# A change to a kernel

A Trainium2 kernel in raw Bass. Each change is traced through the code before it is run; then its result is given, and at the end why.

## The inputs

The reference program's inputs, by name, type and shape:

~~~text
L0_attn_x: float32 [32, 256, 128]
L0_attn_qkv_w: float32 [128, 384]
L0_attn_qkv_b: float32 [384]
L0_attn_rq_w: float32 [128, 32]
L0_attn_rq_b: float32 [32]
L0_attn_rkv_w: float32 [128, 64]
L0_attn_rkv_b: float32 [64]
L0_attn_rout_w: float32 [32, 128]
L0_attn_rout_b: float32 [128]
L0_attn_out_w: float32 [128, 128]
L0_attn_out_b: float32 [128]
L0_attn_gl_w: float32 [8, 1]
L0_attn_gr_w: float32 [8, 1]
L0_ffn_weight: float32 [128, 128]
L0_ffn_ln_gamma: float32 [128]
L0_ffn_ln_beta: float32 [128]
L1_attn_W_qkv: float32 [128, 384]
L1_attn_b_qkv: float32 [384]
L1_attn_W_out: float32 [128, 128]
L1_attn_b_out: float32 [128]
L1_attn_w_sur: float32 [128]
L1_attn_b_sur: float32 []
L1_attn_threshold: float32 []
L1_ffn_w1_w: float32 [512, 128]
L1_ffn_w1_s: float32 [512]
L1_ffn_w2_w: float32 [512, 128]
L1_ffn_w2_s: float32 [512]
L1_ffn_h1_w: float32 [512, 512]
L1_ffn_h1_s: float32 [512]
L1_ffn_h2_w: float32 [512, 512]
L1_ffn_h2_s: float32 [512]
L1_ffn_w3_w: float32 [128, 512]
L1_ffn_w3_s: float32 [128]
~~~

## The kernel

This version passes the check below. Parts that the changes do not touch are left out, as marked.

~~~python
from contextlib import ExitStack
import numpy as np
import concourse.bass as bass
from concourse import mybir
F32 = mybir.dt.float32
BF16 = mybir.dt.bfloat16
I32 = mybir.dt.int32
ALU = mybir.AluOpType
ACT = mybir.ActivationFunctionType
AX_X = mybir.AxisListType.X
P = 128
NB, T, D = 32, 256, 128
BLK = T // P
H, HD = 16, 8
HP = H // 2
NLAT, LH, LD = 64, 4, 32
POOL = T // NLAT
HID = 512
HC = HID // P
BANK = 512
# ... lines 21 to 29 left out
SCOLS = H * T + H * P
UNIT = 2 * BANK
UNITS = SCOLS // UNIT
def shape_constants():
    bf = np.dtype("bfloat16")
# ... lines 35 to 38 left out
    own = (k < q)
    first = own | ((q == 0) & (k == 0))
# ... lines 41 to 49 stand in the diff
        chunk = (b * P + q) // POOL
# ... lines 51 to 57 stand in the diff
        sel[MLO + h, h, :] = 1
    for p in range(LH // 2):
# ... lines 60 to 71 left out
class Sequence:
    def __init__(self, t, lag):
        self.t, self.lag = t, lag
    def index(self):
        return self.t - self.lag
class Signal:
    def __init__(self, sem, per=1, step=1, start=0):
        self.sem, self.per, self.step, self.start = sem, per, step, start
    def at(self, s, n=None):
        n = self.per if n is None else n
        each = self.per * self.step
        return s.t * each + (n * self.step + self.start - s.lag * each)
# ... lines 84 to 97 stand in the diff
    def use(self, run, name):
        before = 0
# ... lines 100 to 107 left out
        self.ap, self.full, self.free, self.count = buffer.ap, buffer.full, buffer.free, count
    def wait_free(self, pe):
        pe.wait_ge(self.free, self.count + 1)
    def wait_full(self, eng):
        eng.wait_ge(self.full, self.count + 1)
    def wait_drained(self, eng):
        eng.wait_ge(self.free, self.count + 2)
# ... lines 115 to 117 left out
def build(nc, A, out):
    ctx = ExitStack()
    with ctx:
        def sb(name, shape, dt=F32):
            return ctx.enter_context(nc.sbuf_tensor(name, list(shape), dt))
# ... lines 123 to 125 left out
        def sig(name, per=1, step=1, start=0):
            s = Signal(sem(name), per, step, start)
            if start:
# ... lines 129 to 137 stand in the diff
        w_rq, b_rq = sb("w_rq", [P, LD]), sb("b_rq", [LD, 1])
# ... lines 139 to 148 left out
        h1t, h2t = sb("h1t", [P, HC, HID]), sb("h2t", [P, HC, HID])
        s1, s2, g1, g2 = (sb(n, [P, HC]) for n in ("s1", "s2", "g1", "g2"))
# ... lines 151 to 154 left out
        zc, zs = sb("zc", [P, SCOLS]), sb("zs", [P, SCOLS])
# ... lines 156 to 172 left out
        xn, xf = sb("xn", [P, BLK, D]), sb("xf", [P, BLK, D])
# ... lines 174 to 190 left out
        local, lat = sb("local", [P, BLK, D]), sb("lat", [P, BLK, LD])
# ... lines 192 to 195 left out
        mixed, out_t = gr, sb("out_t", [P, T])
# ... lines 197 to 202 left out
        xn1_t = sb("xn1_t", [P, T])
# ... lines 204 to 208 left out
        emb = sb("emb", [P, BLK, 2 * D])
# ... lines 210 to 231 stand in the diff
            for k, ap in enumerate(aps):
                full, free = sem(f"{name}_full{k}"), sig(f"{name}_free{k}", start=1).sem
# ... lines 234 to 236 left out
        unit = ring("unit", [pu[:, 0, :], pu[:, 1, :]], UNIT_USES)
        misc = ring("misc", [pm[:, 0, :], pm[:, 1, :]], MISC_USES)
        avuse = ring("av", [pav[:, :]], AV_USES)
# ... lines 240 to 249 left out
        xn_ready, xres_ready, xf_ready = sig("xn_ready", start=1), sig("xres_ready", start=1), sig("xf_ready")
# ... lines 251 to 255 left out
        stacked = [sig("stacked0", 3, 16, start=1), sig("stacked1", 3, 16, start=1)]
# ... lines 257 to 261 left out
        var1, rstd1, xn1_ready, x1res_ready = sig("var1"), sig("rstd1"), sig("xn1_ready"), sig("x1res_ready")
        imp_ready, eimp_ready = sig("imp_ready"), sig("eimp_ready")
# ... lines 264 to 271 stand in the diff
        dve_link = {F: sig("dve_first", DVE_LINKS[F]), M: sig("dve_middle", DVE_LINKS[M]), L: sig("dve_last", DVE_LINKS[L]), E: sig("dve_end", DVE_LINKS[E])}
        act_link = {M: sig("act_middle", 2), L: sig("act_last", 1)}
        pool_link = {M: sig("pool_middle", 3)}
        class Links:
# ... lines 276 to 282 left out
                    after(self.eng)
# ... lines 284 to 290 stand in the diff
        def phases(eng, iteration):
            for phase in PHASES:
# ... lines 293 to 302 left out
        for name, dst in (("ident", ident), ("ident_bf", ident_bf), ("win0", win0), ("win1", win1), ("cau0", cau0),
                          ("cau1", cau1), ("winl", winl), ("winl_t", winl_t), ("sel", sel), ("lat_cols", lat_cols), ("lat_rows", lat_rows),
                          ("lat_ones", rv_st)):
# ... lines 306 to 322 left out
        for dst, name in ((s1, "L1_ffn_w1_s"), (s2, "L1_ffn_w2_s"), (g1, "L1_ffn_h1_s"), (g2, "L1_ffn_h2_s")):
            loads.append((dst[:], A[name + "_cols"]))
        x_seq = A["L0_attn_x"].rearrange("b (k p) d -> b p k d", p=P)
        out_seq = out.rearrange("b (k p) d -> b p k d", p=P)
        x_chunk = A["L0_attn_x"].rearrange("b t d -> (b t) d").rearrange("(c n p) d -> c p n d", p=P, n=PRE)
        @block.sync
        def _(sp):
# ... lines 330 to 337 left out
            def stack(layer, s, run):
# ... lines 339 to 350 left out
                if layer == 0 and run.middle is not None:
                    unit(run, f"exp{UNITS - 1}").wait_full(sp)
                    apart(sp)
                if layer == 1 and run.last is not None:
                    unit(run, f"cosh{UNITS - 1}").wait_full(sp)
                    apart(sp)
                half = P // 2
                for e in range(2):
                    sp.dma_start(q_st[layer][e * half:(e + 1) * half, :, e, :],
# ... lines 360 to 378 stand in the diff
            phases(sp, iteration)
            sp.wait_ge(out_done.sem, out_done.at(Sequence(NB - 1, 0)))
        @block.vector
        def _(dve):
# ... lines 383 to 483 left out
            def heads_reduced(u, n, blocks, op, negate):
                heads, width = (8, P) if n < 2 else (4, T)
                h = 8 * n if n < 2 else 4 * (n - 2)
                dst = blocks[0 if n < 2 else 1][:, h:h + heads]
                u.wait_full(dve)
                V.tensor_reduce(out=dst, in_=u.ap.rearrange("p (h k) -> p h k", k=width), axis=AX_X, op=op, negate=negate).then_inc(u.free, 1)
# ... lines 490 to 534 left out
            def gate_logits(m):
                dve.wait_ge(gsum_ready.sem, gsum_ready.at(m))
                V.tensor_reduce(out=glog[:], in_=gl[:].rearrange("p k (h d) -> p (k h) d", d=HD), axis=AX_X, op=ALU.add).then_inc(glog_ready.sem, 1)
            def gate_sigmoid(m):
                dve.wait_ge(gexp_ready.sem, gexp_ready.at(m))
                V.tensor_scalar(gate[:], gexp[:], 0.5, 0.5, ALU.mult, ALU.add).then_inc(gate_ready.sem, 1)
# ... lines 541 to 584 left out
            def spikes(l, link):
                dve.wait_ge(eimp_ready.sem, eimp_ready.at(l))
                link(V.tensor_scalar(eimp[:], eimp[:], 1.0, None, ALU.add))
                link(V.reciprocal(eimp[:], eimp[:]))
                V.tensor_scalar(spike[:], eimp[:], thresh[:], None, ALU.is_gt).then_inc(spike_ready.sem, 1)
# ... lines 590 to 603 left out
            def sum_cosh(l, n):
                c = slice(n * UNIT, (n + 1) * UNIT)
                dve.wait_ge(sqrt_done.sem, sqrt_done.at(l, n + 1))
                V.tensor_tensor(zc[:, c], zc[:, c], zs[:, c], ALU.add).then_inc(sum_done.sem, 1)
            def least_squares(l, link):
                dve.wait_ge(zln_ready.sem, zln_ready.at(l))
                z3 = zd[:].rearrange("p (k h) -> p k h", k=BLK)
                link(V.scalar_tensor_tensor(nmax[1][:], z3, -1.0, z3, ALU.mult, ALU.mult))
                link(V.tensor_copy(nmax2[1][:, :, 0:H], nmax[1][:]))
                V.tensor_tensor(nmax2[1][:, :, MLO:MLO + H], nmax[1][:], nmax2[1][:, :, 0:H], ALU.subtract).then_inc(nmax_ready[1].sem, 1)
            def shift(run, l, n):
                c = slice(n * UNIT, (n + 1) * UNIT)
                dve.wait_ge(sq_done[n % 2].sem, sq_done[n % 2].at(l, n // 2 + 1))
# ... lines 617 to 638 stand in the diff
                    if f and n == 3:
# ... lines 640 to 661 stand in the diff
                    if l:
# ... lines 663 to 667 left out
                if f:
                    split(0, f, link[F])
                if m:
# ... lines 671 to 712 stand in the diff
                for one in link.values():
                    one.end()
            phases(dve, iteration)
        @block.gpsimd
        def _(pool):
            G = nc.gpsimd
            RMAX, RADD = bass.bass_isa.ReduceOp.max, bass.bass_isa.ReduceOp.add
            pool.wait_ge(cols_ready, 1)
            G.partition_all_reduce(wall[:], wcol[:], P, RADD).then_inc(all_ready, 1)
# ... lines 722 to 750 left out
            def gate_products(run, link):
                misc(run, "rem").wait_drained(pool)
                G.tensor_tensor(d4(gr), d4(remote), bc(gate_r[:].unsqueeze(1), [P, BLK * H, HD]), ALU.mult)
                avuse(run, "avT0").wait_drained(pool)
                link(G.tensor_tensor(d4(gl), d4(local), bc(gate_l[:].unsqueeze(1), [P, BLK * H, HD]), ALU.mult))
                G.tensor_tensor(gl[:], gl[:], gr[:], ALU.add).then_inc(gsum_ready.sem, 1)
            def mix(m, link):
# ... lines 758 to 760 left out
                G.tensor_tensor(mixed[:], gr[:], remote[:], ALU.add).then_inc(mixed_ready.sem, 1)
            def square(l, n):
# ... lines 763 to 768 stand in the diff
                c = prob1[:, n * UNIT:(n + 1) * UNIT]
                t = c.rearrange("p (h q) -> p h q", q=T)[:, :, 0:P] if n < 4 else c.rearrange("p (h q) -> p h q", q=P)
# ... lines 771 to 778 stand in the diff
                if l:
                    if e:
# ... lines 781 to 790 stand in the diff
                if f:
                    if m:
                        misc(run, "y0").wait_drained(pool)
                    pool.wait_ge(x_in.sem, x_in.at(f))
                    G.tensor_tensor(xres[:], x[:], bc(b_out0[:].unsqueeze(1), [P, BLK, D]), ALU.add).then_inc(xres_ready.sem, 1)
# ... lines 796 to 808 left out
        def _(act):
            S = nc.scalar
            act.wait_ge(weights_ready, 1)
            LOG_EXP, GELU = "natural_log_exp_and_others", "gelu_and_others"
# ... lines 813 to 831 left out
            def copied(u, dst, src):
                u.wait_full(act)
                S.activation(dst, src, ACT.Copy).then_inc(u.free, 1)
# ... lines 835 to 845 left out
            def importance_exp(run, m):
                if run.last:
                    act.wait_ge(spike_ready.sem, spike_ready.at(run.last))
                act.wait_ge(imp_ready.sem, imp_ready.at(m))
                S.activation(eimp[:], imp[:], ACT.Exp, scale=-1.0).then_inc(eimp_ready.sem, 1)
            def norm_exps(m, link):
                act.wait_ge(mink_ready.sem, mink_ready.at(m))
                link(S.activation(lnw[:], mink[:], ACT.Ln))
                S.activation(rnom[:], lnw[:], ACT.Exp, scale=-0.5)
                link(S.activation(nom[:], lnw[:], ACT.Exp, scale=0.5))
                S.activation(epos[:], nom[:], ACT.Exp)
                S.activation(eneg[:], nom[:], ACT.Exp, scale=-1.0).then_inc(exps_ready.sem, 1)
            def operands1(run, m):
                u = misc(run, "embT")
                u.wait_full(act)
                if run.first:
                    act.wait_ge(parts_ready[0].sem, parts_ready[0].at(run.first))
                S.activation(qk_t[:], u.ap, ACT.Copy).then_inc(u.free, 1)
                u.wait_drained(act)
                hi_part(1, run.first, m)
            def silu(run, l, c):
# ... lines 867 to 890 stand in the diff
                S.activation(zd[:], zmin[:], ACT.Ln).then_inc(zln_ready.sem, 1)
            def log(l, n):
                c = slice(n * UNIT, (n + 1) * UNIT)
                act.wait_ge(sum_done.sem, sum_done.at(l, n + 1))
                S.activation(zs[:, c], zc[:, c], ACT.Ln).then_inc(ln_done.sem, 1)
            def square_log(l, n):
                c = slice(n * UNIT, (n + 1) * UNIT)
                act.wait_ge(ln_done.sem, ln_done.at(l, n + 1))
                S.activation(zs[:, c], zs[:, c], ACT.Square).then_inc(sq_done[1].sem, 1)
            def weights1(run, n):
                c = slice(n * UNIT, (n + 1) * UNIT)
# ... lines 902 to 918 stand in the diff
                    latent_weights(run)
# ... lines 920 to 978 stand in the diff
                    one.end()
            phases(act, iteration)
        @block.tensor
        def _(pe):
            PE = nc.tensor
            pe.wait_ge(weights_ready, 1)
            def scores_by_query(u, layer, n, masks):
# ... lines 986 to 989 left out
                for b in range(2):
                    bank = u.ap[:, b * BANK:(b + 1) * BANK]
                    for s in range(per):
# ... lines 993 to 999 stand in the diff
                for b in range(2):
# ... lines 1001 to 1005 left out
                    for s, hp in enumerate(pairs):
# ... lines 1007 to 1009 left out
                        if shifts:
                            products += [(u.ap[:, o + e * w:o + (e + 1) * w], sel[:, 2 * hp + e, :], m_t[layer][:, queries]) for e in range(2)]
# ... lines 1012 to 1020 stand in the diff
                    for g in range(4):
# ... lines 1022 to 1028 stand in the diff
                    for v in range(4):
                        last = PE.transpose(use_t.ap[:, k * BANK + v * P:k * BANK + (v + 1) * P], o_t[:, v, k * P:(k + 1) * P], ident[:])
                last.then_inc(use_t.full, 1)
            def transposed(u, srcs):
                u.wait_free(pe)
                for n, src in enumerate(srcs):
                    last = PE.transpose(u.ap[:, n * P:(n + 1) * P], src, ident[:])
                last.then_inc(u.full, 1)
            def maxima_t(u, layer, s):
                pe.wait_ge(nmax_ready[layer].sem, nmax_ready[layer].at(s))
                u.wait_free(pe)
                for k in range(BLK):
                    last = PE.transpose(u.ap.bitcast(BF16)[:, k * P:(k + 1) * P], nmax2[layer][:, k, :], ident_bf[:])
                last.then_inc(u.full, 1)
            def project0(run):
                u = misc(run, "qk")
                misc(run, "xT").wait_drained(pe)
                u.wait_free(pe)
                PE.matmul(u.ap[:, 0:T], w_qkv0[:, 0:D], xn_t[:], start=True, stop=True)
                PE.matmul(u.ap[:, T:2 * T], w_qkv0[:, D:2 * D], xn_t[:], start=True, stop=True).then_inc(u.full, 1)
# ... lines 1049 to 1061 left out
            def latent_scores(run, m):
# ... lines 1063 to 1067 left out
                PE.matmul(u.ap, ident_bf[:], winl[:], start=False, stop=True).then_inc(u.full, 1)
            def latent_scores_t(run):
                u = misc(run, "lexp")
                misc(run, "mT").wait_drained(pe)
                u.wait_free(pe)
# ... lines 1073 to 1079 stand in the diff
                misc(run, "lexp").wait_drained(pe)
                pe.wait_ge(rv_ready.sem, rv_ready.at(m))
                for p in range(LH // 2):
                    last = PE.matmul(u.ap[0:2 * LD, 0:T], rv_st[:, p, :], prob_l[:, p, :], start=(p == 0), stop=(p == LH // 2 - 1))
                last.then_inc(u.full, 1)
            def latent_tokens(run):
                misc(run, "lo").wait_drained(pe)
# ... lines 1087 to 1118 left out
            def project1(run, m):
                pe.wait_ge(xn1_ready.sem, xn1_ready.at(m))
                transposed(misc(run, "x1T"), [xn1[:, 0, :], xn1[:, 1, :]])
                misc(run, "x1T").wait_drained(pe)
                for k, name in enumerate(("qkv1a", "qkv1b")):
                    u = misc(run, name)
                    u.wait_free(pe)
                    PE.matmul(u.ap[:, 0:3 * D], xn1_t[:, k * P:(k + 1) * P], w_qkv1[:], start=True, stop=True).then_inc(u.full, 1)
            def feed1(run, c):
                u = misc(run, f"f1_{c}")
# ... lines 1129 to 1137 stand in the diff
                    o = 2 * a + c
                    for k in range(HC):
# ... lines 1140 to 1147 stand in the diff
                    c = slice(k * P, (k + 1) * P)
                    for n in range(HC):
                        last = PE.matmul(u.ap[:, c], hid3[:, n, c], w3t[:, n, :], start=(n == 0), stop=(n == HC - 1))
                last.then_inc(u.full, 1)
            def outputs_t(run):
                avuse(run, "avT1").wait_drained(pe)
                transposed(misc(run, "yT"), [y1[:, 0, :], y1[:, 1, :]])
            def output(run):
                misc(run, "yT").wait_drained(pe)
                u = misc(run, "y1")
                u.wait_free(pe)
                for k in range(BLK):
                    c = slice(k * P, (k + 1) * P)
# ... lines 1161 to 1199 stand in the diff
                    if m:
# ... lines 1201 to 1207 left out
                    if m and n == 5:
# ... lines 1209 to 1248 stand in the diff
       "L0_ffn_ln_beta", "L1_attn_W_qkv", "L1_attn_b_qkv", "L1_attn_W_out", "L1_attn_b_out", "L1_attn_w_sur", "L1_attn_b_sur",
# ... lines 1250 to 1269 left out
~~~

## The check

Each version is built for the chip and then run in the instruction-level simulator with its race detector on. The run must end, and the outputs must be finite and agree with the reference within bounds. A version can fail by a data race, a semaphore race, a deadlock, NaN or inf, wrong values, a read of memory that it has not written, or a refusal by the build. The simulator fills memory that was never written with NaN and refuses most reads of bytes that still belong to an earlier tile.

## Change 1, to the kernel above

~~~diff
--- before.py
+++ after.py
@@ -41,9 +41,9 @@
     prev = (k >= q) & (k >= 1)
     neg = lambda ok: np.where(ok, 0.0, -BIG)
     c["win0"] = np.tile(neg(first), (1, 4)).astype(bf)
-    c["win1"] = np.tile(np.concatenate([neg(prev), neg(own)], 1), (1, 2)).astype(bf)
+    c["win1"] = np.concatenate([neg(prev), neg(own)], 1).astype(bf)
     c["cau0"] = np.tile(-neg(k <= q), (1, 4)).astype(bf)
-    c["cau1"] = np.tile(np.concatenate([np.zeros((P, P)), -neg(k <= q)], 1), (1, 2)).astype(bf)
+    c["cau1"] = np.concatenate([np.zeros((P, P)), -neg(k <= q)], 1).astype(bf)
     lat = np.arange(NLAT)[None, :]
     blocks = []
     for b in range(BLK):
@@ -51,7 +51,7 @@
         blocks.append(np.tile(neg((lat < chunk) | ((chunk == 0) & (lat == 0))), (1, LH)))
     c["winl"] = np.concatenate(blocks, 1).astype(bf)
     ok = (np.arange(P)[:, None] % NLAT) < np.arange(T)[None, :] // POOL
-    c["winl_t"] = np.tile(neg(ok), (1, LH // 2)).astype(bf)
+    c["winl_t"] = neg(ok).astype(bf)
     sel = np.zeros((P, H + LH // 2, P), np.float32)
     for h in range(H):
         sel[h, h, :] = 1
@@ -84,14 +84,22 @@
 class Phase:
     def __init__(self, t0, trips, stages):
         self.t0, self.trips, self.stages = t0, trips, stages
-LAG = {"first": 0, "middle": 1, "last": 2, "end": 3}
-PHASES = [Phase(0, 1, ("first",)), Phase(1, 1, ("first", "middle")), Phase(2, 1, ("first", "middle", "last")),
-          Phase(3, NB - 3, ("first", "middle", "last", "end")),
-          Phase(NB, 1, ("middle", "last", "end")), Phase(NB + 1, 1, ("last", "end")), Phase(NB + 2, 1, ("end",))]
+LAG = {"first": 0, "middle": 1, "last": 2, "end": 3, "out": 4}
+def pipeline_phases():
+    deepest = max(LAG.values())
+    at_work = lambda t: tuple(n for n, lag in LAG.items() if 0 <= t - lag < NB)
+    single = lambda t: Phase(t, 1, at_work(t))
+    head, tail = range(deepest + 1), range(NB, NB + deepest)
+    return [single(t) for t in head] + [Phase(deepest + 1, NB - deepest - 1, tuple(LAG))] + [single(t) for t in tail]
+PHASES = pipeline_phases()
 class Run:
     def __init__(self, phase, t):
         self.phase, self.t = phase, t
-        self.first, self.middle, self.last, self.end = (Sequence(t, LAG[n]) if n in phase.stages else None for n in LAG)
+        self.first, self.middle, self.last, self.end, self.out = (Sequence(t, LAG[n]) if n in phase.stages else None for n in LAG)
+    def before(self):
+        if self.phase.trips > 1:
+            return Run(self.phase, self.t - 1)
+        return next(Run(p, self.t - 1) for p in PHASES if p.t0 <= self.t - 1 < p.t0 + p.trips)
 class Buffer:
     def __init__(self, ap, uses, full, free):
         self.ap, self.uses, self.full, self.free = ap, uses, full, free
@@ -129,9 +137,9 @@
                 ahead.append(s)
             return s
         ident, ident_bf = sb("ident", [P, P]), sb("ident_bf", [P, P], BF16)
-        win0, win1 = sb("win0", [P, BANK], BF16), sb("win1", [P, BANK], BF16)
-        cau0, cau1 = sb("cau0", [P, BANK], BF16), sb("cau1", [P, BANK], BF16)
-        winl, winl_t = sb("winl", [P, BANK], BF16), sb("winl_t", [P, BANK], BF16)
+        win0, win1 = sb("win0", [P, BANK], BF16), sb("win1", [P, T], BF16)
+        cau0, cau1 = sb("cau0", [P, BANK], BF16), sb("cau1", [P, T], BF16)
+        winl, winl_t = sb("winl", [P, BANK], BF16), sb("winl_t", [P, T], BF16)
         sel = sb("sel", [P, H + LH // 2, P], BF16)
         lat_cols, lat_rows = sb("lat_cols", [P, LH // 2, LD]), sb("lat_rows", [LD, LH])
         w_qkv0, b_qk0, b_v0 = sb("w_qkv0", [P, 3 * D]), sb("b_qk0", [P, 2]), sb("b_v0", [P, D])
@@ -210,22 +218,21 @@
         x1res, spike = sb("x1res", [P, BLK, D]), sb("spike", [P, BLK])
         zmin, zsq, zsr, zd = (sb(n, [P, BLK * H]) for n in ("zmin", "zsq", "zsr", "zd"))
         prob1 = zs
-        y1 = sb("y1", [P, BLK, D])
-        hid1, hid2 = sb("hid1", [P, HC, T]), sb("hid2", [P, HC, T])
-        hid3 = hid1
-        xffn, xout = sb("xffn", [P, BLK, D]), sb("xout", [P, BLK, D])
+        y1 = local
+        hid1, hid2, hid3 = (sb(n, [P, HC, T]) for n in ("hid1", "hid2", "hid3"))
+        xatt, xold = sb("xatt", [P, BLK, D]), sb("xold", [P, BLK, D])
         scr = nc.dram_tensor("scr", [2, 2, P, len(SLOTS), T], BF16, kind="Internal").ap()
         pu = ctx.enter_context(nc.psum_tensor("pu", [P, 2, UNIT], F32))
         pav = ctx.enter_context(nc.psum_tensor("pav", [P, 2 * BANK], F32))
         pm = ctx.enter_context(nc.psum_tensor("pm", [P, 2, BANK], F32))
-        F, M, L, E = "first", "middle", "last", "end"
+        F, M, L, E, O = "first", "middle", "last", "end", "out"
         UNIT_USES = ([(M, f"max{n}") for n in range(UNITS)] + [(L, f"min{n}") for n in range(UNITS)]
                      + [use for n in range(UNITS) for use in ((M, f"exp{n}"), (L, f"cosh{n}"))]
                      + [(L, f"sub{n}") for n in range(UNITS)])
-        MISC_USES = [(E, "yT"), (M, "lmax"), (E, "y1"), (M, "mT"), (F, "xT"), (F, "qk"), (M, "lexp"), (M, "lo"), (M, "loT"), (M, "latT"),
-                     (M, "rem"), (L, "f1_0"), (L, "f1_1"), (L, "f1_2"), (L, "f1_3"), (F, "rqkv"), (F, "v"), (L, "f2_0"), (L, "f2_1"),
-                     (M, "mixT"), (M, "y0"), (L, "f3_0"), (M, "x1T"), (M, "qkv1a"), (M, "qkv1b"), (L, "f3_1"), (L, "mT1"), (L, "yffn"),
-                     (M, "embT")]
+        MISC_USES = [(M, "lmax"), (M, "mT"), (F, "xT"), (E, "yT"), (F, "qk"), (E, "y1"), (M, "lexp"), (M, "lo"), (M, "loT"), (M, "latT"),
+                     (M, "rem"), (E, "f2_0"), (E, "f2_1"), (L, "f1_0"), (L, "f1_1"), (L, "f1_2"), (L, "f1_3"), (F, "rqkv"), (F, "v"),
+                     (M, "mixT"), (M, "y0"), (M, "x1T"), (M, "qkv1a"), (M, "qkv1b"), (L, "mT1"), (O, "yffn"),
+                     (E, "f3_0"), (M, "embT"), (E, "f3_1")]
         AV_USES = [(E, "av1"), (E, "avT1"), (M, "av0"), (M, "avT0")]
         def ring(name, aps, uses):
             buffers = []
@@ -264,8 +271,11 @@
         mink_ready, exps_ready, emb_ready = (sig(n) for n in ("mink_ready", "exps_ready", "emb_ready"))
         v1_ready, spike_ready = sig("v1_ready"), sig("spike_ready")
         zmin_ready, zsr_ready, zsum_ready, zln_ready = (sig(n) for n in ("zmin_ready", "zsr_ready", "zsum_ready", "zln_ready"))
-        squared, sqrt_done, sum_done, ln_done, exp1_done, masked1 = (
-            sig(n, UNITS) for n in ("squared", "sqrt_done", "sum_done", "ln_done", "exp1_done", "masked1"))
+        sqrt_done, sum_done, ln_done, exp1_done, masked1 = (
+            sig(n, UNITS) for n in ("sqrt_done", "sum_done", "ln_done", "exp1_done", "masked1"))
+        SQUARED_BY_POOL = (1, 4)
+        squared = [sig("squared_act", UNITS - len(SQUARED_BY_POOL)), sig("squared_pool", len(SQUARED_BY_POOL))]
+        hid2_ready, hid3_ready, xold_ready = sig("hid2_ready"), sig("hid3_ready"), sig("xold_ready")
         sq_done = [sig(f"sq_done{k}", UNITS // 2) for k in range(2)]
         sil_ready = sig("sil_ready", HC)
         out_done = sig("out_done", 1, 16, start=1)
@@ -284,7 +294,7 @@
             def end(self):
                 assert self.n == self.counter.per, (self.counter.sem, self.n)
         def links_of(eng, counters, run):
-            seqs = {F: run.first, M: run.middle, L: run.last, E: run.end}
+            seqs = {F: run.first, M: run.middle, L: run.last, E: run.end, O: run.out}
             return {n: Links(eng, c, seqs[n]) for n, c in counters.items() if seqs[n] is not None}
         def apart(eng):
             eng.sem_inc(passed, 1)
@@ -360,19 +370,19 @@
                                  scr[layer, 0].rearrange("(p e d) s t -> e (d s) p t", e=2, d=HD)[e]).then_inc(stacked[layer].sem, 16)
                 sp.dma_start(k_st[layer][:], scr[layer, 1].rearrange("(p r) s t -> (r s) p t", p=HP)).then_inc(stacked[layer].sem, 16)
             def iteration(run):
-                f, m, e = run.first, run.middle, run.end
+                f, m, o = run.first, run.middle, run.out
                 if f:
                     sp.wait_ge(xn_ready.sem, xn_ready.at(f, 0))
                     apart(sp)
                     sp.wait_ge(xres_ready.sem, xres_ready.at(f, 0))
                     apart(sp)
                     sp.dma_start(x[:], x_seq[bass.ds(f.index(), 1)].rearrange("o p k d -> p (o k) d")).then_inc(x_in.sem, 16)
-                if e:
-                    misc(run, "y1").wait_drained(sp)
-                    apart(sp)
-                    sp.dma_start(out_seq[bass.ds(e.index(), 1)].rearrange("o p k d -> p (o k) d"), xout[:]).then_inc(out_done.sem, 16)
                 if f:
                     stack(0, f, run)
+                if o:
+                    misc(run, "yffn").wait_drained(sp)
+                    apart(sp)
+                    sp.dma_start(out_seq[bass.ds(o.index(), 1)].rearrange("o p k d -> p (o k) d"), xold[:]).then_inc(out_done.sem, 16)
                 if m:
                     stack(1, m, run)
             sp.wait_ge(zeros_set, 2)
@@ -617,22 +627,32 @@
                 u = unit(run, f"sub{n}")
                 u.wait_full(dve)
                 V.tensor_tensor(zc[:, c], zs[:, c], u.ap, ALU.add).then_inc(u.free, 1)
-            def feed_forward_out(run, l):
-                u = misc(run, "yffn")
+            def hidden(run, name, dst, g, a):
+                u = misc(run, f"{name}_{a}")
                 u.wait_full(dve)
-                dve.wait_ge(x1res_ready.sem, x1res_ready.at(l))
-                V.tensor_tensor(xffn[:], u.ap[:, 0:T].rearrange("p (k d) -> p k d", k=BLK), x1res[:], ALU.add).then_inc(u.free, 1)
-            def output(run, e):
+                for c in range(2):
+                    o = 2 * a + c
+                    last = V.tensor_scalar(dst[:, o, :], u.ap[:, c * T:(c + 1) * T], g[:, o:o + 1], None, ALU.mult)
+                last.then_inc(u.free, 1)
+            def attention_out(run, e):
                 u = misc(run, "y1")
                 u.wait_full(dve)
-                dve.wait_ge(out_done.sem, out_done.at(e, 0))
-                V.tensor_tensor(xout[:], u.ap[:, 0:T].rearrange("p (k d) -> p k d", k=BLK), xffn[:], ALU.add).then_inc(u.free, 1)
+                if run.out:
+                    dve.wait_ge(xold_ready.sem, xold_ready.at(run.out))
+                V.tensor_tensor(xatt[:], u.ap[:, 0:T].rearrange("p (k d) -> p k d", k=BLK), x1res[:], ALU.add).then_inc(u.free, 1)
+            def output(run, o):
+                u = misc(run, "yffn")
+                dve.wait_ge(xold_ready.sem, xold_ready.at(o))
+                u.wait_full(dve)
+                V.tensor_tensor(xold[:], u.ap[:, 0:T].rearrange("p (k d) -> p k d", k=BLK), xold[:], ALU.add).then_inc(u.free, 1)
             def iteration(run):
-                f, m, l, e = run.first, run.middle, run.last, run.end
+                f, m, l, e, o = run.first, run.middle, run.last, run.end, run.out
                 link = links_of(dve, dve_link, run)
                 zblocks = [zmin[:, 0:H], zmin[:, H:2 * H]]
                 nblocks = [nmax[0][:, 0, 0:H], nmax[0][:, 1, 0:H]]
                 for n in range(UNITS):
+                    if m:
+                        heads_reduced(unit(run, f"max{n}"), n, nblocks, ALU.max, True)
                     if f and n == 1:
                         dve.wait_ge(x_in.sem, x_in.at(f))
                         moments(st, mv, ve, x, LN_EPS, var0, link[F])
@@ -640,22 +660,21 @@
                         normed(xn, x, mv, rs, rstd0, f).then_inc(xn_ready.sem, 1)
                         dve.wait_ge(xn_ready.sem, xn_ready.at(f))
                         moments(st, mv, ve2, xn, FFN_LN_EPS, var0b, link[F])
-                    if e and n == 4:
-                        head_norm(1, avuse(run, "avT1"), y1, link[E], spike)
-                    if m:
-                        heads_reduced(unit(run, f"max{n}"), n, nblocks, ALU.max, True)
                 if m:
                     latent_maxima(run, m, link[M])
-                if e:
-                    output(run, e)
-                if l:
-                    spikes(l, link[L])
                 if f:
                     normed(xf, xn, mv, rs2, rstd0b, f).then_inc(xf_ready.sem, 1)
-                if l:
-                    for n in range(UNITS):
+                for n in range(UNITS):
+                    if l:
                         heads_reduced(unit(run, f"min{n}"), n, zblocks, ALU.min, False)
+                    if e and n == 1:
+                        head_norm(1, avuse(run, "avT1"), y1, link[E], spike)
+                if l:
                     clamp_minima(run)
+                if e:
+                    attention_out(run, e)
+                if l:
+                    spikes(l, link[L])
                 if f:
                     pool_tokens(run, f, link[F])
                 for n in range(UNITS):
@@ -671,42 +690,60 @@
                     remote_bias(run)
                 if l:
                     sum_minima(l)
-                    for n in range(UNITS):
+                    for n in range(3):
                         sum_cosh(l, n)
+                if e:
+                    hidden(run, "f2", hid2, g1, 0)
+                if l:
+                    sum_cosh(l, 3)
                 if m:
                     head_norm(0, avuse(run, "avT0"), local, link[M])
-                if l:
+                if e:
+                    hidden(run, "f2", hid2, g1, 1)
+                if l:
+                    sum_cosh(l, 4)
+                if m:
+                    gate_logits(m)
+                if l:
+                    sum_cosh(l, 5)
                     for c in range(HC):
                         silu_product(run, l, c)
                 if m:
-                    gate_logits(m)
+                    gate_sigmoid(m)
                 if f:
                     latent_projections(run, f)
                     values0(run, f)
                 if m:
-                    gate_sigmoid(m)
                     layer0_out(run, m)
                 if f:
                     misc(run, "xT").wait_drained(dve)
                     clip_input(f)
                 if m:
                     moments(st1, mv1, ve1, x1, LN_EPS, var1, link[M])
+                if l:
+                    least_squares(l, link[L])
+                if m:
                     normed(xn1, x1, mv1, rs1, rstd1, m).then_inc(xn1_ready.sem, 1)
                     importance(m, link[M])
                     projections1(run, m, link[M])
+                if l:
+                    shift(run, l, 0)
+                if o:
+                    output(run, o)
+                if l:
+                    shift(run, l, 1)
+                if m:
                     sinh_series(m, link[M])
-                if l:
-                    least_squares(l, link[L])
-                    shift(run, l, 0)
-                    shift(run, l, 1)
-                if m:
                     embedding(m, link[M])
-                if l:
-                    feed_forward_out(run, l)
+                if e:
+                    hidden(run, "f3", hid3, g2, 0)
+                if l:
                     shift(run, l, 2)
                     shift(run, l, 3)
                 if m:
                     split(1, m, link[M])
+                if e:
+                    hidden(run, "f3", hid3, g2, 1)
                 if l:
                     shift(run, l, 4)
                     shift(run, l, 5)
@@ -763,6 +800,10 @@
                 c = slice(n * UNIT, (n + 1) * UNIT)
                 pool.wait_ge(ln_done.sem, ln_done.at(l, n + 1))
                 G.tensor_tensor(zs[:, c], zs[:, c], zs[:, c], ALU.mult).then_inc(sq_done[0].sem, 1)
+            def square_cosh(run, l, n):
+                c = slice(n * UNIT, (n + 1) * UNIT)
+                unit(run, f"cosh{n}").wait_drained(pool)
+                G.tensor_tensor(zs[:, c], zc[:, c], zc[:, c], ALU.mult).then_inc(squared[1].sem, 1)
             def causal(l, n):
                 pool.wait_ge(exp1_done.sem, exp1_done.at(l, n + 1))
                 apart(pool)
@@ -771,8 +812,12 @@
                 G.affine_select(out=t, in_=t, compare_op=ALU.is_ge, fill=0.0, base=0, pattern=[[0, 4 if n < 4 else 8], [1, P]],
                                 channel_multiplier=-1).then_inc(masked1.sem, 1)
             def iteration(run):
-                f, m, l, e = run.first, run.middle, run.last, run.end
+                f, m, l, e, o = run.first, run.middle, run.last, run.end, run.out
                 link = links_of(pool, pool_link, run)
+                if o:
+                    pool.wait_ge(out_done.sem, out_done.at(o, 0))
+                    apart(pool)
+                    G.tensor_copy(xold[:], xatt[:]).then_inc(xold_ready.sem, 1)
                 if f:
                     power(rs, ve, var0, rstd0, f)
                     power(rs2, ve2, var0b, rstd0b, f)
@@ -781,10 +826,15 @@
                         avuse(run, "av1").wait_full(pool)
                     apart(pool)
                     G.tensor_copy(v_st[1][:, :, :, 0:HD], v_new[:].rearrange("p k (h d) -> p k h d", d=HD)).then_inc(v1_ready.sem, 1)
+                    if e:
+                        misc(run, "y1").wait_drained(pool)
                     G.tensor_tensor(x1res[:], x1[:], bc(b_out1[:].unsqueeze(1), [P, BLK, D]), ALU.add).then_inc(x1res_ready.sem, 1)
-                if m:
-                    for n in range(UNITS):
+                for n in range(UNITS):
+                    if m:
                         window(run, n)
+                    if l and n in SQUARED_BY_POOL:
+                        square_cosh(run, l, n)
+                if m:
                     window_edge(m)
                     gate_products(run, link[M])
                     mix(m, link[M])
@@ -867,24 +917,22 @@
                 u = misc(run, f"f1_{c}")
                 u.wait_full(act)
                 S.activation(hid1[:, c, :], u.ap[:, 0:T], ACT.Silu, scale=s1[:, c:c + 1]).then_inc(sil_ready.sem, 1)
-            def gelu(run, name, dst, g, a):
-                u = misc(run, f"{name}_{a}")
-                u.wait_full(act)
-                for c in range(2):
-                    o = 2 * a + c
-                    last = S.activation(dst[:, o, :], u.ap[:, c * T:(c + 1) * T], ACT.Gelu, scale=g[:, o:o + 1])
-                last.then_inc(u.free, 1)
+            def gelu(layer, done):
+                flat = layer[:].rearrange("p c t -> p (c t)")
+                S.activation(flat, flat, ACT.Gelu).then_inc(done.sem, 1)
             def square_cosh(run, n):
                 c = slice(n * UNIT, (n + 1) * UNIT)
                 unit(run, f"cosh{n}").wait_drained(act)
-                S.activation(zs[:, c], zc[:, c], ACT.Square).then_inc(squared.sem, 1)
+                S.activation(zs[:, c], zc[:, c], ACT.Square).then_inc(squared[0].sem, 1)
             def minima_root(l, link):
                 act.wait_ge(zmin_ready.sem, zmin_ready.at(l))
                 link(S.activation(zsq[:], zmin[:], ACT.Square))
                 S.activation(zsr[:], zsq[:], ACT.Sqrt, bias=minus1[:]).then_inc(zsr_ready.sem, 1)
             def root(l, n):
                 c = slice(n * UNIT, (n + 1) * UNIT)
-                act.wait_ge(squared.sem, squared.at(l, n + 1))
+                by_pool = n in SQUARED_BY_POOL
+                earlier = sum((k in SQUARED_BY_POOL) == by_pool for k in range(n + 1))
+                act.wait_ge(squared[by_pool].sem, squared[by_pool].at(l, earlier))
                 S.activation(zs[:, c], zs[:, c], ACT.Sqrt, bias=minus1[:]).then_inc(sqrt_done.sem, 1)
             def minima_log(l):
                 act.wait_ge(zsum_ready.sem, zsum_ready.at(l))
@@ -902,17 +950,19 @@
                 unit(run, f"sub{n}").wait_drained(act)
                 S.activation(prob1[:, c], zc[:, c], ACT.Exp, scale=-SCALE).then_inc(exp1_done.sem, 1)
             def iteration(run):
-                f, m, l, e = run.first, run.middle, run.last, run.end
+                f, m, l, e, o = run.first, run.middle, run.last, run.end, run.out
                 link = links_of(act, act_link, run)
                 if e:
                     copied(avuse(run, "av1"), o_t[:].rearrange("p v t -> p (v t)"), pav[:, :])
-                    u = misc(run, "yT")
-                    copied(u, out_t[:], u.ap[:, 0:T])
                 if m:
                     u = misc(run, "mT")
                     copied(u, m_t[0][:], u.ap.bitcast(BF16)[:, 0:T])
                 if f:
                     transposes0(run, f)
+                if e:
+                    u = misc(run, "yT")
+                    copied(u, out_t[:], u.ap[:, 0:T])
+                if f:
                     operands0(run, f)
                 S.preload_act_table_set(LOG_EXP)
                 if m:
@@ -920,59 +970,65 @@
                 for n in range(UNITS + 1):
                     if m and n < UNITS:
                         weights0(run, n)
-                    if l and n:
+                    if l and n and n - 1 not in SQUARED_BY_POOL:
                         square_cosh(run, n - 1)
                 if m:
                     u = misc(run, "latT")
                     copied(u, lat_t[:], u.ap[0:LD, 0:T])
                 if l:
                     minima_root(l, link[L])
-                    for n in range(UNITS):
+                    for n in range(4):
                         root(l, n)
                 if m:
                     copied(avuse(run, "av0"), o_t[:].rearrange("p v t -> p (v t)"), pav[:, :])
+                if l:
+                    root(l, 4)
+                    root(l, 5)
                 if l:
                     for c in range(HC):
                         silu(run, l, c)
                 S.preload_act_table_set(GELU)
                 if m:
                     gate_tanh(m)
-                if l:
-                    gelu(run, "f2", hid2, g1, 0)
-                    gelu(run, "f2", hid2, g1, 1)
+                if o:
+                    misc(run.before(), "f3_0").wait_drained(act)
+                    misc(run.before(), "f3_1").wait_drained(act)
+                    gelu(hid3, hid3_ready)
+                if e:
+                    misc(run, "f2_0").wait_drained(act)
+                    misc(run, "f2_1").wait_drained(act)
+                    gelu(hid2, hid2_ready)
+                S.preload_act_table_set(LOG_EXP)
+                if l:
+                    minima_log(l)
                 if m:
                     u = misc(run, "mixT")
                     copied(u, out_t[:], u.ap[:, 0:T])
                 if l:
-                    gelu(run, "f3", hid3, g2, 0)
-                if m:
-                    u = misc(run, "x1T")
-                    copied(u, xn1_t[:], u.ap[:, 0:T])
-                if l:
-                    gelu(run, "f3", hid3, g2, 1)
-                S.preload_act_table_set(LOG_EXP)
-                if l:
-                    minima_log(l)
                     log(l, 0)
                     log(l, 1)
                     square_log(l, 1)
+                    log(l, 2)
+                if m:
+                    u = misc(run, "x1T")
+                    copied(u, xn1_t[:], u.ap[:, 0:T])
+                if l:
                     u = misc(run, "mT1")
                     copied(u, m_t[1][:], u.ap.bitcast(BF16)[:, 0:T])
-                if m:
-                    importance_exp(run, m)
-                    norm_exps(m, link[M])
-                if l:
-                    log(l, 2)
                     log(l, 3)
                     square_log(l, 3)
                     weights1(run, 0)
+                if m:
+                    importance_exp(run, m)
+                    norm_exps(m, link[M])
+                if l:
                     weights1(run, 1)
-                if m:
-                    operands1(run, m)
-                if l:
                     log(l, 4)
                     log(l, 5)
                     square_log(l, 5)
+                if m:
+                    operands1(run, m)
+                if l:
                     for n in range(2, UNITS):
                         weights1(run, n)
                 for one in link.values():
@@ -993,7 +1049,10 @@
                         h = (8 * n if n < 2 else 4 * (n - 2)) + per * b + s
                         PE.matmul(bank[:, s * width:(s + 1) * width], q_st[layer][:, h // 2, h % 2, q], k_st[layer][:, h // 2, 0:width],
                                   start=(s == 0), stop=False)
-                    last = PE.matmul(bank, ident_bf[:], masks[0 if n < 2 else 1][:], start=False, stop=True)
+                    mask = masks[0 if n < 2 else 1]
+                    wide = mask.shape[1]
+                    for o in range(0, BANK, wide):
+                        last = PE.matmul(bank[:, o:o + wide], ident_bf[:], mask[:], start=False, stop=(o + wide == BANK))
                 last.then_inc(u.full, 1)
             def scores_by_key(u, layer, n, scores, shifts):
                 u.wait_free(pe)
@@ -1012,9 +1071,10 @@
                     for k, (dst, a, b_) in enumerate(products):
                         last = PE.matmul(dst, a, b_, start=(k == 0), stop=(k == len(products) - 1))
                 last.then_inc(u.full, 1)
-            def attend(use, layer, prob):
-                use.wait_free(pe)
-                for v in range(4):
+            def attend(use, layer, prob, groups=range(4)):
+                if 0 in groups:
+                    use.wait_free(pe)
+                for v in groups:
                     for g in range(4):
                         h = 4 * v + g
                         PE.matmul(use.ap[32 * g:32 * g + 32, v * T:(v + 1) * T], v_st[layer][:, 0, h, :], prob[:, h * T:(h + 1) * T], start=True, stop=False)
@@ -1022,7 +1082,8 @@
                         h = 4 * v + g
                         last = PE.matmul(use.ap[32 * g:32 * g + 32, v * T + P:(v + 1) * T], v_st[layer][:, 1, h, :],
                                          prob[:, H * T + h * P:H * T + (h + 1) * P], start=False, stop=True)
-                last.then_inc(use.full, 1)
+                if 3 in groups:
+                    last.then_inc(use.full, 1)
             def attended_t(use_t, layer):
                 use_t.wait_free(pe)
                 for k in range(BLK):
@@ -1073,7 +1134,8 @@
                 for p in range(LH // 2):
                     PE.matmul(u.ap[:, p * T:(p + 1) * T], rk_m[:, 2 * p:2 * p + 2, :].rearrange("p h l -> p (h l)"), rq_t[:], start=(p == 0), stop=False)
                     PE.matmul(u.ap[:, p * T:(p + 1) * T], sel[:, H + p, :], m_t[0][:], start=False, stop=False)
-                PE.matmul(u.ap, ident_bf[:], winl_t[:], start=False, stop=True).then_inc(u.full, 1)
+                    last = PE.matmul(u.ap[:, p * T:(p + 1) * T], ident_bf[:], winl_t[:], start=False, stop=(p == LH // 2 - 1))
+                last.then_inc(u.full, 1)
             def latent_attend(run, m):
                 u = misc(run, "lo")
                 u.wait_free(pe)
@@ -1129,9 +1191,7 @@
                 u.wait_free(pe)
                 PE.matmul(u.ap[:, 0:T], w1t[:, c * P:(c + 1) * P], xn1_t[:], start=True, stop=True)
                 PE.matmul(u.ap[:, T:2 * T], w2t[:, c * P:(c + 1) * P], xn1_t[:], start=True, stop=True).then_inc(u.full, 1)
-            def feed(run, name, a, w, src, prior):
-                for p in prior:
-                    misc(run, p).wait_drained(pe)
+            def feed(run, name, a, w, src):
                 u = misc(run, f"{name}_{a}")
                 u.wait_free(pe)
                 for c in range(2):
@@ -1140,8 +1200,6 @@
                         last = PE.matmul(u.ap[:, c * T:(c + 1) * T], w[:, k, o * P:(o + 1) * P], src[:, k, :], start=(k == 0), stop=(k == HC - 1))
                 last.then_inc(u.full, 1)
             def feed_out(run):
-                misc(run, "f3_0").wait_drained(pe)
-                misc(run, "f3_1").wait_drained(pe)
                 u = misc(run, "yffn")
                 u.wait_free(pe)
                 for k in range(BLK):
@@ -1161,39 +1219,43 @@
                     last = PE.matmul(u.ap[:, c], out_t[:, c], w_out1[:], start=True, stop=True)
                 last.then_inc(u.full, 1)
             def iteration(run):
-                f, m, l, e = run.first, run.middle, run.last, run.end
+                f, m, l, e, o = run.first, run.middle, run.last, run.end, run.out
                 maxima = lambda *units: [scores_by_query(unit(run, f"max{n}"), 0, n, (win0, win1)) for n in units if m]
+                minima = lambda *units: [scores_by_query(unit(run, f"min{n}"), 1, n, (cau0, cau1)) for n in units if l]
                 shifts = lambda *units: [scores_by_key(unit(run, f"sub{n}"), 1, n, False, True) for n in units if l]
                 if m:
                     pe.wait_ge(stacked[0].sem, stacked[0].at(m))
-                maxima(0)
+                maxima(0, 1)
                 if e:
                     pe.wait_ge(v1_ready.sem, v1_ready.at(e))
                     pe.wait_ge(masked1.sem, masked1.at(e))
-                    attend(avuse(run, "av1"), 1, prob1)
-                maxima(1, 2)
+                for v in range(4):
+                    if e:
+                        attend(avuse(run, "av1"), 1, prob1, [v])
+                    maxima(v + 2)
+                if m:
+                    latent_scores(run, m)
                 if e:
                     attended_t(avuse(run, "avT1"), 1)
-                maxima(3, 4)
+                if l:
+                    pe.wait_ge(stacked[1].sem, stacked[1].at(l))
+                minima(0)
+                if m:
+                    maxima_t(misc(run, "mT"), 0, m)
+                minima(1)
+                if f:
+                    pe.wait_ge(xf_ready.sem, xf_ready.at(f))
+                    transposed(misc(run, "xT"), [xn[:, 0, :], xn[:, 1, :], xf[:, 0, :], xf[:, 1, :]])
+                minima(2)
                 if e:
                     outputs_t(run)
-                if m:
-                    latent_scores(run, m)
-                maxima(5)
+                minima(3)
+                if f:
+                    project0(run)
+                minima(4)
                 if e:
                     output(run)
-                if m:
-                    maxima_t(misc(run, "mT"), 0, m)
-                if l:
-                    pe.wait_ge(stacked[1].sem, stacked[1].at(l))
-                for n in range(UNITS):
-                    if f and n == 1:
-                        pe.wait_ge(xf_ready.sem, xf_ready.at(f))
-                        transposed(misc(run, "xT"), [xn[:, 0, :], xn[:, 1, :], xf[:, 0, :], xf[:, 1, :]])
-                    if f and n == 3:
-                        project0(run)
-                    if l:
-                        scores_by_query(unit(run, f"min{n}"), 1, n, (cau0, cau1))
+                minima(5)
                 if m:
                     latent_scores_t(run)
                 for n in range(UNITS):
@@ -1209,40 +1271,43 @@
                         latent_back(run)
                 if m:
                     latent_project(run)
+                if e:
+                    misc(run.before(), "f1_2").wait_drained(pe)
+                    misc(run.before(), "f1_3").wait_drained(pe)
+                    feed(run, "f2", 0, h1t, hid1)
+                if m:
                     pe.wait_ge(masked0.sem, masked0.at(m))
                     attend(avuse(run, "av0"), 0, prob0)
-                if l:
-                    feed1(run, 0)
-                    feed1(run, 1)
+                if e:
+                    feed(run, "f2", 1, h1t, hid1)
                 if m:
                     attended_t(avuse(run, "avT0"), 0)
                 if l:
-                    feed1(run, 2)
-                    feed1(run, 3)
+                    for c in range(HC):
+                        feed1(run, c)
                 if f:
                     project_latent(run, f)
                     project_values0(run)
-                if l:
-                    feed(run, "f2", 0, h1t, hid1, ("f1_2", "f1_3"))
-                    feed(run, "f2", 1, h1t, hid1, ())
                 if m:
                     layer0_out(run, m)
-                if l:
-                    feed(run, "f3", 0, h2t, hid2, ("f2_0", "f2_1"))
-                if m:
                     project1(run, m)
                 if l:
-                    feed(run, "f3", 1, h2t, hid2, ())
                     maxima_t(misc(run, "mT1"), 1, l)
                     misc(run, "mT1").wait_drained(pe)
                 shifts(0, 1)
-                if l:
+                if o:
+                    pe.wait_ge(hid3_ready.sem, hid3_ready.at(o))
                     feed_out(run)
-                shifts(2)
+                if e:
+                    pe.wait_ge(hid2_ready.sem, hid2_ready.at(e))
+                    feed(run, "f3", 0, h2t, hid2)
                 if m:
                     pe.wait_ge(emb_ready.sem, emb_ready.at(m))
                     transposed(misc(run, "embT"), [emb[:, 0, 0:D], emb[:, 1, 0:D], emb[:, 0, D:2 * D], emb[:, 1, D:2 * D]])
-                shifts(3, 4, 5)
+                shifts(2, 3)
+                if e:
+                    feed(run, "f3", 1, h2t, hid2)
+                shifts(4, 5)
             phases(pe, iteration)
 _IN = ["L0_attn_x", "L0_attn_qkv_w", "L0_attn_qkv_b", "L0_attn_rq_w", "L0_attn_rq_b", "L0_attn_rkv_w", "L0_attn_rkv_b", "L0_attn_rout_w",
        "L0_attn_rout_b", "L0_attn_out_w", "L0_attn_out_b", "L0_attn_gl_w", "L0_attn_gr_w", "L0_ffn_weight", "L0_ffn_ln_gamma",
~~~

### Trace

1. Hunks in order.
 - Constants: win1, cau1 and winl_t halve to 256 columns (tables and SBUF tensors).
 - Phases: a fifth stage "out" with lag 4, generated PHASES, and `Run.before`.
 - Buffers: y1 aliases `local`, hid3 becomes its own tensor, xffn/xout become xatt/xold.
 - MISC_USES is reordered: f2/f3 move to E, yffn moves to O.
 - `squared` splits in two; hid2_ready, hid3_ready and xold_ready are new.
 - SP: the output DMA moves to stage O and reads xold.
 - DVE: `hidden`, `attention_out`, `output`, and a new order.
 - Pool: the xold copy, `square_cosh` for units 1 and 4, a y1 wait.
 - ACT: in-place gelu, root waits, a new order.
 - PE: masks in pieces, attend in groups, a new order.

2. Phases. `head` gives t=0..4. The steady phase has t0=5 and 32-5=27 trips, t=5..31. `tail` gives 32..35. At t=4 all five stages run. `before` at t=5 uses the steady phase with t-1=4; phase 4 has the same stages, so an affine count gives the right number. At t=32 `next` finds the steady phase (5<=31<32). The body of `use` is not printed.

3. Masks. win1 is 128+128=256 wide. The loop `for o in range(0, BANK, wide)` runs o=0 and 256, with stop on the second; win0 runs once. Could `start=False` on each half spoil the sums? The Trainium skill's PSUM page says a first matmul clears the bank's bits, and later writes overwrite where clear and add where set. The mask adds to scores already written in the same bank. winl_t is added per p in the same way. Values are unchanged.

4. Misc ring. If uses alternate over the two buffers, the even ones are lmax, xT, qk, lexp, loT, rem, f2_1, f1_1, f1_3, v, y0, qkv1a, mT1, f3_0, f3_1; the odd ones are mT, yT, y1, lo, latT, f2_0, f1_0, f1_2, rqkv, mixT, x1T, qkv1b, yffn, embT. The order of PE calls in `iteration` is lmax, mT, xT, yT, qk, y1, lexp..rem, f2_0, f2_1, f1_0..3, rqkv, v, mixT, y0, x1T, qkv1a/b, mT1, yffn, f3_0, embT, f3_1. It matches the list.

5. Does hid1 survive until f2? At t, f2 (E) reads what silu_product wrote at t-1, and PE waits for f1_2 and f1_3 of `run.before()`. The silu of t overwrites hid1 only after f1_c is full, and both `feed(run, "f2", ...)` calls precede feed1 on PE. Matmuls complete in program order per the TensorE page. Closed.

6. hid2 and hid3. hid2: DVE `hidden` writes it, ACT gelu waits until f2_0 and f2_1 are drained, PE waits hid2_ready. The next overwrite follows DVE's own wait for f3_1 full. hid3: written at t, gelu at t+1 after the drained waits on `run.before()`, feed_out after hid3_ready, and the next `hidden("f3")` comes after `output` has waited for yffn full. Both cycles close.

7. x1res: attention_out no longer waits x1res_ready. Who orders Pool's write at t-1 before DVE's read at t? From t=4 on, xold_ready is incremented by a later Pool instruction. At t=3 `run.out` is None. At t=2, however, M runs, and gate_logits waited gsum_ready, which Pool raises after the x1res instruction. The overwrite at t waits `misc(run, "y1").wait_drained(pool)`; t=2 has no reader. Sequence 31 is written at t=33 and read at t=34.

8. xatt and xold. Pool copies xatt at t; at t-1 it waited for y1 drained inside the L block. At t=34 L is absent, so t=35 lacks that wait. Is that a race? The copy at t=35 waits out_done of sequence 30; that DMA waited for yffn drained by `output` at t=34, and attention_out stands before it on the FIFO of DVE. Ordered. attention_out's overwrite waits xold_ready. xold's own reuse waits out_done.at(o,0)=16(t-4)+1. The arithmetic yffn + (y1 + x1res) is as before.

9. y1 = local. head_norm(1) writes it early at t; Pool's reads of local at t-1 end before gsum_ready, or before mixed_ready if the unseen part of `mix` reads it too, and DVE's layer0_out waits on y0, which derives from mixed. head_norm(0) writes after attention_out has waited for y1 full, which follows the yT transposes on PE.

10. squared. root's `earlier` is 1,1,2,3,2,4 for n=0..5, on the right semaphore. Pool writes zs (also prob1) after cosh n is drained, hence after PE's av1 reads; the older exp is ordered by Pool's own wait on exp1_done in causal. The operands are fp32 in SBUF, legal for GpSimd.

11. Deadlock. Head: DVE reduces min0, min1, then head_norm(1); PE puts avT1 before minima(0). min5 needs `output`, which needs only yT drained by ACT, where mT, xT, yT, qk follow PE's order. Pool waits y1 drained before window; nothing up to that point needs the windows.
 Middle: f2_0 needs latT drained, f2_1 needs rem drained; DVE takes f2_0, avT0, f2_1 in PE's order. ACT takes av0 after root 3, roots 4 and 5 next. gelu(hid2) waits hidden f2 1, which precedes the silu products.
 End: minima_log now comes before mixT, and zsum is early. sub0, sub1, yffn, f3_0, embT, sub2, sub3, f3_1 on PE meet shift 0, output, shift 1, embedding, hidden f3 0, shifts 2 and 3, split, hidden f3 1 on DVE. weights1(0) before norm_exps needs shift 0, which DVE issues before sinh_series. Pool's tail of squares and causals is not printed; ACT keeps log 2, log 3, weights 0, weights 1, log 4. No cycle found.

12. Space. Per partition: -1536 (masks), -1024 (y1), -2048 (xffn, xout), +4096 (hid3), +2048 (xatt, xold) = +1536 bytes; four more semaphores. The totals cannot be formed from printed lines.

13. Links. DVE head_norm, moments and the rest keep their calls, so the counts asserted in `end` stand; O has none and links_of skips it. At t=35 only O runs: Pool copy, gelu(hid3), feed_out, output, DMA.

14. Weighing. No fault was met. The riskiest access is attention_out's read of x1res at t=3 without its own wait, closed by gate_logits' wait on gsum_ready at t=2; next is the xatt copy at t=35. A pass is forecast, with the remaining doubt on unseen lines, space and slot order.

Verdict before the run: it passes the check (chance of passing: 79 in 100).

### Result

The version passed the check.

## Why change 1 passed

A near version failed with a data race:

~~~text
RaceCondition: Single-core race (core 0)
READ(xold) without proper synchronization with prior op WRITE(xold) which is Pool instruction #1161, but this READ is only synchronized with Pool instructions through #1160.
Prior Instruction I-3013 :  PL TensorCopy out=[dt.float32@xold_set:[[256, 128], [1, 256]]] in=[dt.float32@xatt_set:[[256, 128], [1, 256]]]  update:S[xold_ready]++1
Current Instruction I-2438 : DVE TensorTensor wait:S[misc_full1]>=448 out=[dt.float32@xold_set:[[256, 128], [1, 256]]] in=[dt.float32@pm_set+512:[[1024, 128], [1, 256]], dt.float32@xold_set:[[256, 128], [1, 256]]] op=AluOpType.add  update:S[misc_free1]++1
~~~

From that version to this one:

~~~diff
--- before.py
+++ after.py
@@ -643,4 +643,5 @@
             def output(run, o):
                 u = misc(run, "yffn")
+                dve.wait_ge(xold_ready.sem, xold_ready.at(o))
                 u.wait_full(dve)
                 V.tensor_tensor(xold[:], u.ap[:, 0:T].rearrange("p (k d) -> p k d", k=BLK), xold[:], ALU.add).then_inc(u.free, 1)
~~~

The easiest place to break is DVE's `output`, which reads `xold` after Pool's `G.tensor_copy(xold[:], xatt[:])`. Where stages E and O both run (t=4 to 34), `attention_out` already makes DVE wait for that copy: `if run.out:` `dve.wait_ge(xold_ready.sem, xold_ready.at(run.out))`, and it stands before `output` on DVE. The last phase, t=35, has stage O only. `attention_out` is not called there, so this wait disappears.

`yffn` full does not replace it. PE raises it after `hid3_ready` from ACT, and no printed wait on that path covers Pool's copy.

The line that holds is `dve.wait_ge(xold_ready.sem, xold_ready.at(o))` inside `output`, the only difference from the near version. That version's message names the pair: Pool TensorCopy I-3013, Pool #1161, and DVE TensorTensor I-2438, ordered with Pool only through #1160. Its wait `misc_full1>=448` fits t=35. `MISC_USES` has 29 entries, 14 at odd places, and 14 × 32 = 448, so with alternating buffers, as `pm_set+512` suggests, this is the buffer's last use: `yffn` of sequence 31. That the near version was covered at t=4 to 34 follows from the code. The rule, that a read needs proper synchronization with the prior write, is in the message. Chip: not run.

The trace in hindsight. The forecast was right, but the deciding line was not the one weighed. Step 8 ordered `xatt` and the reuse of `xold`, yet left out DVE's read of `xold` in `output` and never cited its wait. Step 13 listed "At t=35 only O runs" and did not connect it.

Step 11 is false in "DVE takes f2_0, avT0, f2_1 in PE's order": PE issues f2_0, av0, f2_1, then avT0. It does no harm, as PE's f2_1 needs only `rem` drained.

Step 8 is also false in "The arithmetic yffn + (y1 + x1res) is as before": the removed lines formed y1 + (yffn + x1res), so the terms are the same but the rounding order is not.

Step 14's "riskiest access" was `x1res` at t=3, not `xold` at t=35.

The pass settles the open doubts on space, slot order and deadlock for the simulator. Steps 4 and 11 leaned on left-out ring and Pool lines.

To carry over. When a pipeline gains a stage, trace the tail phase where only that stage runs: a wait that a reader borrowed from another stage's code on the same engine is gone there, so the reader needs its own unless another chain of waits still covers the write, as for `xatt` in step 8.
